# A change to a kernel

A Trainium2 kernel in raw Bass. Each change is traced through the code before it is run; then its result is given, and at the end why.

## The inputs

The reference program's inputs, by name, type and shape:

~~~text
x: float32 [3125, 128]
src: int32 [103125]
dst: int32 [103125]
edge_attr_64: float32 [103125, 64]
L0_gnn_W1: float32 [128, 128]
L0_gnn_b1: float32 [128]
L0_gnn_W2: float32 [128, 128]
L0_gnn_b2: float32 [128]
L1_gnn_W: float32 [128, 128]
L1_gnn_att: float32 [4, 32]
L2_gnn_gamma: float32 [128]
L2_gnn_beta: float32 [128]
L2_gnn_Wl: float32 [128, 256]
L2_gnn_bl: float32 [256]
L2_gnn_Wr: float32 [128, 256]
L2_gnn_br: float32 [256]
L2_gnn_att: float32 [2, 128]
L2_gnn_res_W: float32 [128, 128]
L2_gnn_bias: float32 [128]
L3_gnn_k2f_W: float32 [64, 128]
L3_gnn_Wi: float32 [128, 128]
L3_gnn_bi: float32 [128]
L3_gnn_Wj: float32 [128, 128]
L3_gnn_bj: float32 [128]
L3_gnn_res_int_W1: float32 [3, 128, 128]
L3_gnn_res_int_b1: float32 [3, 128]
L3_gnn_res_int_W2: float32 [3, 128, 128]
L3_gnn_res_int_b2: float32 [3, 128]
L3_gnn_dense_W: float32 [128, 128]
L3_gnn_dense_b: float32 [128]
L3_gnn_u: float32 [128]
L3_gnn_res_at_W1: float32 [2, 128, 128]
L3_gnn_res_at_b1: float32 [2, 128]
L3_gnn_res_at_W2: float32 [2, 128, 128]
L3_gnn_res_at_b2: float32 [2, 128]
~~~

## The kernel

This version passes the check below. Parts that the changes do not touch are left out, as marked.

~~~python
import math
from contextlib import ExitStack
import numpy as np
import concourse.bass as bass
from concourse import mybir
ALU = mybir.AluOpType
ACT = mybir.ActivationFunctionType
AX = mybir.AxisListType
F32 = mybir.dt.float32
I32 = mybir.dt.int32
BF16 = mybir.dt.bfloat16
FP16 = mybir.dt.float16
P = 128
F = 128
WIN = 20
PARTS = 3
WROWS = WIN * PARTS
HROWS = 64
SUB = 4
TILE = P * SUB
SENT = SUB - 1
RING = 4
DEEP = 6
# ... lines 24 to 27 left out
NEAR = 2.0 ** 97
CHUNK = 512
BANKS = 8
GROUP = 24
BATCH = 4
MERGED = 8
# ... lines 34 to 36 left out
HEADS2 = 2
STRIDE1 = WIN
STRIDE2 = 32
def ceil_div(a, b):
    return -(-a // b)
# ... lines 42 to 44 left out
        self.two = slot % 2
def over_tiles(eng, tiles, stages, head=1, ring=RING):
    full = tiles // ring
# ... lines 48 to 61 left out
def wait_count(eng, sem, count):
    if not isinstance(count, int) or count > 0:
        eng.wait_ge(sem, count)
# ... lines 65 to 67 left out
        self.n_nodes = ins["x"].shape[1] * P
        self.blocks = ins["x"].shape[1]
        self.tiles = ins["src_flat"].shape[0]
        self.last_stage = ExitStack()
    def sb(self, name, shape, dt=F32):
        return self.ctx.enter_context(self.nc.sbuf_tensor(name, shape, dt))
class Heads:
    def __init__(self, k, layer, heads, stride, tiles):
        self.heads, self.stride, self.cells = heads, stride, heads * stride
        self.lanes = self.cells if layer == 1 else 2 * self.cells
# ... lines 78 to 81 left out
        self.own = k.sb(f"own{layer}", [self.lanes, F if layer == 1 else heads])
        self.partial = k.partial[:, 0:self.zs * tiles * WIN].rearrange("p (z t n) -> p z t n", z=self.zs, n=WIN)
# ... lines 84 to 87 left out
    def sem(self, name):
        s = self.ctx.enter_context(self.nc.semaphore(f"{self.name}_{name}"))
        self.sems.append(s)
        return s
# ... lines 92 to 117 left out
    return out
def load_everything(k):
    nc, ins = k.nc, k.ins
# ... lines 121 to 130 stand in the diff
    k.stat = k.sb("stat", [P, B])
    k.stat2 = k.sb("stat2", [P, B])
    k.wide = k.sb("wide", [P, 2, N])
    k.cells = B * WIN
    nq = T * SUB
# ... lines 136 to 140 left out
    k.first = k.sb("first", [P, T])
    k.base = k.sb("base", [P, T])
    k.base_i = k.sb("base_i", [P, T], I32)
    k.first_i = k.base_i
    k.win_off = k.sb("win_off", [P, 1])
    k.win_step = k.sb("win_step", [P, 1])
    k.passes_i = k.sb("passes_i", [P, 1], I32)
    k.rebuild_i = k.sb("rebuild_i", [P, 1], I32)
# ... lines 149 to 158 stand in the diff
    k.soft1 = Heads(k, 1, HEADS1, STRIDE1, T)
    k.soft2 = Heads(k, 2, HEADS2, STRIDE2, T)
    k.neg_raw = k.sb("neg_raw", [P, 2])
    k.neg_top = k.sb("neg_top", [P, T])
    k.weight_sum = k.sb("weight_sum", [P, T])
    k.iota_i = k.wide[:, 0, 0:k.cells].bitcast(I32)
# ... lines 165 to 169 left out
    k.ident = k.sb("ident", [P, P])
    k.ones = k.sb("ones", [P, P])
    k.lower = k.sb("lower", [P, P])
    k.eps = k.sb("eps", [P, 1])
    k.half = k.sb("half", [P, 1])
    k.head_row = k.sb("head_row", [HEADS2, HEADS2 * P])
# ... lines 176 to 190 stand in the diff
    room = k.h[:, :, :].rearrange("p b f -> p (b f)")
    k.more_g = [room[:, i * SUB * 2 * F:(i + 1) * SUB * 2 * F].rearrange("p (j f) -> p j f", f=2 * F)
                for i in range(2)]
    k.more_pair = room[:, 2 * SUB * 2 * F:2 * SUB * 2 * F + TILE].bitcast(BF16)
    more = room[:, 2 * SUB * 2 * F + TILE:].bitcast(BF16)
# ... lines 196 to 204 left out
    k.edge_rows = [k.sb(f"edge_rows{i}", [P, TILE]) for i in range(2)]
# ... lines 206 to 211 left out
    k.parts1 = nc.dram_tensor("parts1", [N, PARTS, F], BF16).ap()
    k.parts2 = nc.dram_tensor("parts2", [N, PARTS, 2 * F], BF16).ap()
    k.local_rows = nc.dram_tensor("local_rows", [T, TILE], BF16).ap()
    k.sums = [nc.dram_tensor(f"sums{j}", [N + P, F], F32).ap() for j in range(SENT)]
# ... lines 216 to 220 left out
    matrices, rows, columns = (k.sb(name, [P, ins[name].shape[1]]) for name in ("matrices", "rows", "columns"))
# ... lines 222 to 224 left out
        at = 0
# ... lines 226 to 230 left out
    one, two = k.soft1, k.soft2
# ... lines 232 to 241 left out
    with Stage(k, "setup") as st:
        loaded, made, flat = st.sem("loaded"), st.sem("made"), st.sem("flat")
# ... lines 244 to 343 left out
    nc, T = k.nc, k.tiles
# ... lines 345 to 363 left out
    cols = k.tiles * SUB
# ... lines 365 to 382 left out
    for b, at, n in local_blocks(k):
        pe.transpose(k.bank[b][0:n, 0:P], k.local[:, at:at + n], k.ident[:, :]).then_inc(lo.turned, 1)
def copy_locals(k, act, lo):
    for b, at, n in local_blocks(k):
# ... lines 387 to 389 left out
    flat = k.local_rows.rearrange("t (j e) -> (t j) e", e=P)
    for b, at, n in local_blocks(k):
# ... lines 392 to 396 left out
    passes = ceil_div(k.n_nodes, WIN)
# ... lines 398 to 419 left out
    k.passes = nc.values_load(k.passes_i[0:1, 0:1], min_val=1, max_val=passes,
                              skip_runtime_bounds_check_because="it is 1 or the number of windows")
# ... lines 422 to 431 left out
class Rows:
    def __init__(self, weight, bias, table, parts):
        self.weight, self.bias, self.table, self.parts = weight, bias, table, parts
        self.width = weight.shape[1]
def project(k, name, src, jobs, clears=(), residual=None, late=(), fetch=()):
# ... lines 437 to 440 left out
    U, S = len(units), RING
    split = J - 1
    held = k.wide[:, :, :].rearrange("p a n -> p (a n)")
# ... lines 444 to 448 left out
    def rows(u, i):
        n = columns(u)
        kept = held[:, u * CHUNK:u * CHUNK + n] if jobs[i].table is not None else flat(u % S)[:, 0:n]
        return kept.rearrange("p (b f) -> p b f", f=width)
# ... lines 453 to 455 left out
        size = PARTS * CHUNK
# ... lines 457 to 460 left out
    with Stage(k, name) as st:
# ... lines 462 to 464 left out
        residual_ready, residual_taken, cleared = st.sem("residual_ready"), st.sem("residual_taken"), st.sem("cleared")
        pool_cleared = st.sem("pool_cleared")
        fetched = st.sem("fetched")
        with st.block() as block:
# ... lines 469 to 511 left out
            def _(act):
                for n in range(U + 2):
                    if n < U:
                        act.wait_ge(taken, n * J + split + 1)
                        wait_count(act, stored[n % S], 16 * (n // S))
                        act.copy(piece(n)[:, :, 0, :], rows(n, split)).then_inc(rounded[0], 1)
                    if 0 <= n - 1 < U:
                        act.wait_ge(cut1, n)
                        act.copy(piece(n - 1)[:, :, 1, :], rest(n - 1)).then_inc(rounded[1], 1)
                    if n - 2 >= 0:
                        act.wait_ge(cut2, n - 1)
                        act.copy(piece(n - 2)[:, :, 2, :], rest(n - 2)).then_inc(rounded[2], 1)
                if residual is not None:
                    for c, (lo, hi) in list(enumerate(cs))[1::2]:
                        act.wait_ge(residual_ready, c + 1)
                        act.activation(residual[2][:, lo:hi], k.bank[c][:, 0:hi - lo], ACT.Identity,
                                       bias=residual[1]).then_inc(residual_taken, 1)
            @block.gpsimd
# ... lines 530 to 535 stand in the diff
                    pool.tensor_tensor(rest(n), rows(n, split), piece(n)[:, :, 0, :], ALU.subtract).then_inc(cut1, 1)
                if late[1::2]:
                    pool.wait_ge(ready, U * J)
                    wait_count(pool, residual_ready, 0 if residual is None else len(cs))
                for ap, value in late[1::2]:
                    pool.memset(ap, value).then_inc(pool_cleared, 1)
                pool.wait_ge(cut1, U)
                wait_count(pool, pool_cleared, len(clears) + len(late[1::2]))
            @block.sync
            def _(sp):
                def store_rows(u):
                    lo, hi = units[u]
                    for i, job in enumerate(jobs):
                        if job.table is not None:
                            sp.wait_ge(taken, u * J + i + 1)
                            sp.dma_start(job.table[lo * P:hi * P, :].rearrange("(b p) f -> p b f", p=P),
                                         rows(u, i)).then_inc(kept, 16)
# ... lines 553 to 568 left out
def split_rows(k, name, rows, rest, parts, late=(), clears=()):
# ... lines 570 to 601 left out
        st.sems.extend(landed for landed, count in late)
def normalise(k, name, src, dst, relu=False, weigh=None, turned=None, func=None, scale=1.0, bias=0.0, total=None):
    B, cs = k.blocks, chunks(k.n_nodes)
# ... lines 605 to 609 left out
    apart, both, spread_in, var, root, offset = (room[:, (6 + i) * B:(7 + i) * B] for i in range(6))
# ... lines 611 to 717 left out
        mine = k.sources[:, t.t * SUB + j:t.t * SUB + j + 1]
# ... lines 719 to 721 left out
def gather_sems(st, ring=RING):
# ... lines 723 to 726 left out
def repeated(k, one_pass, rows=False):
# ... lines 728 to 734 left out
    nc, T, B, W = k.nc, k.tiles, k.blocks, WIN
    halves = [(at, min(P, T - at)) for at in range(0, T, P)]
    items = len(halves) * W
    held = k.acc[:, :, :].rearrange("p a n -> p (a n)").bitcast(FP16)
    more = k.h[:, :, :].rearrange("p b f -> p (b f)").bitcast(FP16)
    room = held.shape[1] // (T * SUB)
    same = [(held if w < room else more)[:, w % room * T * SUB:(w % room + 1) * T * SUB] for w in range(W)]
    spare = [k.g[i][:, :, :].rearrange("p j f -> p (j f)") for i in range(DEEP)]
    local = spare[0].bitcast(FP16)[:, 0:T * SUB]
    one = spare[0].bitcast(FP16)[:, T * SUB:T * SUB + 1]
# ... lines 745 to 753 left out
        flat = spare[2 + c // per_low].bitcast(FP16)
# ... lines 755 to 881 left out
        self.g, self.pair, self.par, self.size = g, pair, par, size
        self.t = g * GROUP
def over_groups(eng, tiles, lags, body):
    full, rest = tiles // GROUP, tiles % GROUP
    n = full + (rest > 0)
    deepest = max(lags)
    def static(g):
        return Group(g, g // 2, g % 2, GROUP if g < full else rest) if 0 <= g < n else None
    def moving(pair, par, lag):
        return Group(2 * pair + par - lag, pair - (lag - par + 1) // 2, (par - lag) % 2, GROUP)
    head = ceil_div(deepest + 2, 2)
    for g in range(2 * head):
        body(*[static(g - lag) for lag in lags])
    with eng.Fori(head, full // 2) as pair:
        for par in range(2):
            body(*[moving(pair, par, lag) for lag in lags])
    for g in range(full // 2 * 2, n + deepest):
        body(*[static(g - lag) for lag in lags])
# ... lines 900 to 950 left out
        mm = pe.matmul(bank[:, 0:k.cells], k.low_hot[slot][:, j, :], k.cell_hot[slot][:, j, :],
                       start=(j == 0), stop=(j == SUB - 1))
    return mm
def window_bases(k, eng, t, n):
    return k.nc.values_load_multi_w_load_instructions(
        k.base_i[0:1, bass.ds(t, n)], engines=[eng.engine], min_val=0, max_val=k.n_nodes - WIN,
        skip_runtime_bounds_check_because="the bases are limited to the nodes")[1]
def block_sums(k, pe, parts, g, b, lo=0, hi=None):
    hi = g.size if hi is None else hi
    out = k.bank[4 + g.par][:, lo * WIN:hi * WIN].rearrange("p (t n) -> p t n", n=WIN)
    for c in range(PARTS):
        mm = pe.matmul(out, parts[c][:, b * P:(b + 1) * P],
                       k.counts[g.par][:, lo:hi, b * WIN:(b + 1) * WIN],
                       start=(b == 0 and c == 0), stop=(b == k.blocks - 1 and c == PARTS - 1))
# ... lines 965 to 974 left out
    for lo in range(0, g.size, BATCH):
        n = min(BATCH, g.size - lo)
        for i, at in enumerate(window_bases(k, pool, g.t + lo, n)):
# ... lines 978 to 1164 left out
    for i, at in enumerate(ends):
# ... lines 1166 to 1179 left out
    last = SENT
    full = k.out.shape[0] // CHUNK
# ... lines 1182 to 1194 left out
                                                        st.sem("rows_ready"))
# ... lines 1196 to 1198 left out
            joined, out_ready, begun = st.sem("joined"), st.sem("out_ready"), st.sem("scatters_begun")
# ... lines 1200 to 1229 left out
                    def rows(t):
                        pe.wait_ge(onehot_t_ready, t.t + 1)
                        pe.wait_ge(win_loaded[t.slot], (t.rounds + 1) * 16)
                        wait_count(pe, msg_ready, t.t)
                        pe.sem_inc(products_begun, 1)
                        for j in range(SUB):
                            mm = pe.matmul(rows_bank[:, j * F:(j + 1) * F],
                                           k.onehot_t[t.two][:, j * P:(j + 1) * P],
                                           k.window[t.slot][:, 0:F], start=True, stop=True)
                        mm.then_inc(rows_ready, 1)
# ... lines 1240 to 1377 left out
    repeated(k, one_pass, rows=True)
class Part:
    def __init__(self, k, g):
        self.g, self.first = g, g * 2 * DEEP
        self.size = min(2 * DEEP, k.tiles - self.first) if isinstance(g, int) else 2 * DEEP
    def piece(self, i):
        lo = i * BATCH
# ... lines 1385 to 1387 left out
class RunningMerge:
    STEPS = 9
    def __init__(self, k, st):
        self.k, self.a, self.heads, self.cells = k, k.soft1, HEADS1, k.soft1.cells
        self.planes = k.partial[:, :].rearrange("p (z t n) -> p z t n", z=2, n=WIN)
        self.new, self.change = k.best[0:1, 0:HEADS1], k.best[0:1, HEADS1:2 * HEADS1]
        self.step, self.raised, self.scaled = st.sem("m_step"), st.sem("m_raised"), st.sem("m_scaled")
        self.rescaled, self.added = st.sem("m_rescaled"), st.sem("m_added")
# ... lines 1396 to 1413 left out
        lo, hi = part.piece(i)
# ... lines 1415 to 1434 left out
        k, cells, heads = self.k, self.cells, self.heads
        best, change = bank[:, 320:320 + heads], bank[:, 320 + heads:320 + 2 * heads]
# ... lines 1437 to 1442 left out
        k, cells, heads = self.k, self.cells, self.heads
# ... lines 1444 to 1449 left out
        k, cells, n = self.k, self.cells, part.size
# ... lines 1451 to 1460 left out
        lo, hi = part.piece(i)
        tiles = bass.ds(part.first + lo, hi - lo)
# ... lines 1463 to 1468 left out
        for i, at in zip(range(lo, hi), window_bases(k, dve, part.first + lo, hi - lo)):
# ... lines 1470 to 1474 left out
        k, cells, heads = self.k, self.cells, self.heads
# ... lines 1476 to 1481 left out
        k, half = self.k, self.k.n_nodes // 2
        act.wait_ge(self.raised, part.g + 1)
        wait_count(act, self.added, part.first)
        lo = i % 2 * half
        lanes, factor = (slice(0, P), k.small[:, 1:2]) if i < 2 else (slice(0, self.heads), k.small[0:self.heads, 2:3])
# ... lines 1487 to 1509 left out
        part, past = self.of(t, 1), self.of(t, 2)
# ... lines 1511 to 1534 left out
        last = self.parts() - 1
# ... lines 1536 to 1543 left out
        past, last = self.tail()
# ... lines 1545 to 1555 left out
        past, last = self.tail()
# ... lines 1557 to 1582 left out
    def tail_raise(self, act):
        past, last = self.tail()
# ... lines 1585 to 1587 left out
def attend(k, name, a, table, table_dst):
    gat = a.zs > 1
    width = F * a.zs
    cells, heads, stride = a.cells, a.heads, a.stride
    ring, held = (DEEP + 2, DEEP + 2) if gat else (2 * DEEP, DEEP)
# ... lines 1593 to 1595 left out
    def rows(t):
        if gat:
            return (k.g + k.more_g)[t.slot]
        both = k.g[t.slot // 2][:, :, :].rearrange("p j f -> p (j f)")
        return both[:, t.slot % 2 * TILE:(t.slot % 2 + 1) * TILE].rearrange("p (j f) -> p j f", f=F)
    def window(t):
        return windows[t.slot % held]
    def place_row(t):
        pair = pairs[t.slot % held // 2]
# ... lines 1605 to 1609 left out
    def lanes(t):
        first = t.two * cells if gat else 0
# ... lines 1612 to 1626 left out
    def top_bank(t):
        return k.bank[6][cells:cells + heads, 0:WIN]
    def weights(t):
        return k.edge_rows[t.two][:, 0:SUB * cells].rearrange("p (j c) -> p j c", c=cells)
    def raised(t):
        return k.raised[t.two][lanes(t), :]
    with Stage(k, name) as st:
        gathers_begun, rows_loaded = gather_sems(st, ring)
        loads_begun, scores_begun, turns_begun = st.sem("loads_begun"), st.sem("scores_begun"), st.sem("turns_begun")
        dst_loaded = [st.sem(f"dst_loaded{i}") for i in range(held // 2)]
        win_loaded = [st.sem(f"win_loaded{i}") for i in range(held)]
        onehot_t_ready, z_ready, slope_ready, act_ready = (st.sem("onehot_t_ready"), st.sem("z_ready"),
                                                           st.sem("slope_ready"), st.sem("act_ready"))
        score_ready, top_found, top_ready = st.sem("score_ready"), st.sem("top_found"), st.sem("top_ready")
# ... lines 1641 to 1648 stand in the diff
            @block.sync
            def _(sp):
                store_locals(k, sp, lo)
                sp.wait_ge(lo.limited, 1)
                def loads(pair):
                    ends = window_bases(k, sp, pair.t * 2, 2)
                    wait_count(sp, z_ready, pair.t * 2 + 2 - held)
                    sp.sem_inc(loads_begun, 1)
                    load_pair(k, sp, table_dst, ends, pairs, windows, dst_loaded, win_loaded, pair)
                over_tiles(sp, k.tiles // 2, [(0, loads)], head=2, ring=held // 2)
            @block.gpsimd
            def _(pool):
                for n in range(k.tiles):
# ... lines 1662 to 1667 stand in the diff
                def features(t):
                    pe.wait_ge(win_loaded[t.slot % held], (held_rounds(t) + 1) * 16)
                    pe.wait_ge(onehot_t_ready, t.t + 1)
                    wait_count(pe, act_ready, t.t - 1)
                    g = rows(t)
# ... lines 1673 to 1683 left out
                def scores(t):
# ... lines 1685 to 1695 left out
                    mm.then_inc(score_ready, 1)
                def turn(t):
                    pe.wait_ge(raised_ready, t.t + 1)
                    wait_count(pe, weight_ready, t.t if gat else t.t - 1)
                    pe.sem_inc(turns_begun, 1)
                    if merge:
                        merge.beside_turn(pe, t, merge_bank(t))
                    for j in range(SUB):
                        mm = pe.transpose(weight_bank(t)[:, j * cells:(j + 1) * cells],
                                          raised(t)[:, j * P:(j + 1) * P], k.ident[lanes(t), lanes(t)])
# ... lines 1706 to 1713 stand in the diff
                def sums(t):
                    pe.wait_ge(weight_ready, t.t + 1)
                    wait_count(pe, copied if gat else kept, t.t if gat else t.t - 1)
# ... lines 1717 to 1728 left out
                    mm.then_inc(sums_ready, 1)
# ... lines 1730 to 1778 left out
            def _(dve):
                place(k, dve, lo)
                dve.wait_ge(lo.limited, 1)
# ... lines 1782 to 1787 stand in the diff
                    make_onehot_t(k, dve, place_row(t), place_hot(t)).then_inc(onehot_t_ready, 1)
                def leaky(t):
                    for h in range(a.zs):
                        dve.wait_ge(slope_ready, t.t * a.zs + h + 1)
                        za = k.zact[t.two][:, h, :]
                        m = dve.tensor_tensor(za, za, z_bank(t, h)[:, :], ALU.max)
                    m.then_inc(act_ready, 1)
                def tops(t):
                    dve.wait_ge(score_ready, t.t + 1)
# ... lines 1797 to 1801 left out
                    if gat:
                        wait_count(dve, top_turned, t.t - 1)
                        dve.wait_ge(top_ready, t.t + 1)
                        dve.tensor_scalar(k.top_cells[lanes(t), :], a.place[lanes(t), :],
                                          k.neg_top[lanes(t), bass.ds(t.t, 1)], -1.0, ALU.mult,
                                          ALU.mult).then_inc(cells_ready, 1)
                def edge_weights(t):
                    dve.wait_ge(turned, t.t + 1)
                    if merge:
                        if t.slot == 9 and (not isinstance(t.rounds, int) or t.rounds > 0):
                            dve.wait_ge(kept, t.rounds * ring)
                        merge.read_turn(dve, t, merge_bank(t))
                    wait_count(dve, sums_ready, t.t - 1)
                    dve.tensor_copy(k.edge_rows[t.two][:, 0:SUB * cells], weight_bank(t)).then_inc(weight_ready, 1)
                    if merge:
                        merge.behind_turn(dve, t)
# ... lines 1818 to 1825 stand in the diff
                    dve.wait_ge(sums_turned, t.t + 1)
                    dve.tensor_copy(a.partial[:, :, bass.ds(t.t, 1), :].rearrange("p z t n -> p z (t n)"),
                                    turned_bank(t).rearrange(
                                        "p (z c) -> p z c", z=heads)[:, :, 0:WIN]).then_inc(kept, 1)
                if gat:
                    over_tiles(dve, k.tiles, [(3, tops), (0, onehots), (6, keep_sums), (1, leaky),
                                              (4, best_of_nodes), (4, edge_weights)], ring=ring)
                else:
                    over_tiles(dve, k.tiles, [(0, onehots), (3, tops), (4, edge_weights)], head=3, ring=ring)
                    merge.tail_reads(dve, kept)
def scale_columns(k, dve, a, out, columns, g):
    n = g.size
# ... lines 1838 to 1945 stand in the diff
    with Stage(k, "div1") as st:
        sums_turned, step, ready, taken = st.sem("sums_turned"), st.sem("step"), st.sem("ready"), st.sem("taken")
        with st.block() as block:
# ... lines 1949 to 1960 left out
            def _(dve):
                dve.wait_ge(sums_turned, 1)
                dve.tensor_scalar(k.inverse[:, :], k.bank[7][:, 0:B * heads], 1e-12, None, ALU.max).then_inc(step, 1)
# ... lines 1964 to 1974 left out
                for i, (lo, hi) in enumerate(cs):
                    x = k.x[:, lo // P:hi // P, :]
                    dve.wait_ge(taken, i + 1)
                    dve.tensor_tensor(x, x, k.wide[:, 1, lo:hi].rearrange("p (b f) -> p b f", f=F), ALU.add)
# ... lines 1979 to 1985 stand in the diff
        divided, summed, headed, finished = st.sem("divided"), st.sem("summed"), st.sem("headed"), st.sem("finished")
        with st.block() as block:
# ... lines 1988 to 2003 stand in the diff
                inverse = k.inverse[:, 0:B * heads]
                act.wait_ge(step, 3)
# ... lines 2006 to 2043 left out
def gcn_layer(k):
    nc, B, N = k.nc, k.blocks, k.n_nodes
# ... lines 2046 to 2048 left out
    own = own_rows.rearrange("p (b f) -> p b f", f=F)
# ... lines 2050 to 2052 left out
    clears = [(table[0:N, :].rearrange("(b p) f -> p b f", p=P), zeros.unsqueeze(1).to_broadcast([P, B, F]), k.zeroed)
              for table in k.sums] + [(table[N:N + P, :], zeros, k.zeroed) for table in k.sums]
    split_rows(k, "parts0", own_rows, k.wide[:, 1, :], parts,
               late=[(k.rest_loaded, 16 * len(k.late_loads))], clears=clears)
# ... lines 2057 to 2060 left out
def first_convolution(k, parts):
    units = [(lo // P, hi // P) for lo, hi in chunks(k.n_nodes)]
    U = len(units)
    rows, room, sums = k.wide[:, 0, :], k.wide[:, 1, :], k.acc[:, 0, :]
# ... lines 2065 to 2071 left out
        product_ready, shifted, scaled, turned = (st.sem("product_ready"), st.sem("shifted"), st.sem("scaled"),
                                                  st.sem("turned"))
# ... lines 2074 to 2153 left out
    top, total, inverse = k.stat, k.stat2, k.inverse[:, 0:k.blocks]
    with Stage(k, "conv2") as st:
        product_ready, shifted, topped, raised = (st.sem("product_ready"), st.sem("shifted"), st.sem("topped"),
                                                  st.sem("raised"))
# ... lines 2158 to 2217 left out
def additive_layer(k):
    normalise(k, "n1", k.x, k.h, turned=k.fa, func=ACT.Relu)
    project(k, "proj", k.fa, [Rows(k.w["L1_gnn_W"][:, :], None, k.table1, k.parts1)],
            clears=[(k.acc[:, :, :], 0.0), (k.running[:, :], NEAR)], fetch=[(k.sources[:, :], k.ins["src_edges"])])
# ... lines 2222 to 2225 left out
def gat_layer(k):
    w = k.w
    normalise(k, "n2", k.x, k.h, relu=True)
    inner = k.acc[:, 0, :].rearrange("p (b f) -> p b f", f=F)
    normalise(k, "n2i", k.h, inner, turned=k.fa, func=ACT.Relu, scale=w["L2_gnn_gamma"][:, 0:1],
# ... lines 2231 to 2238 stand in the diff
    repeated(k, one_pass, rows=True)
    divide_gat(k)
def ssp_linear(k, name, src, weight, bias, dst, residual, scratch, keep=None):
    cs = chunks(k.n_nodes)
    low, soft = scratch
    soft = keep if keep is not None else soft
    with Stage(k, name) as st:
        folded, raised, logged, soft_ready = st.sem("folded"), st.sem("raised"), st.sem("logged"), st.sem("soft_ready")
        ready, taken = st.sem("ready"), st.sem("taken")
        with st.block() as block:
            @block.scalar
            def _(act):
                act.preload_act_table_set("natural_log_exp_and_others")
                for c, (lo, hi) in enumerate(cs):
                    act.wait_ge(folded, c + 1)
                    act.activation(low[:, lo:hi], low[:, lo:hi], ACT.Exp).then_inc(raised, 1)
                    act.wait_ge(raised, c + 1)
                    act.activation(low[:, lo:hi], low[:, lo:hi], ACT.Ln, bias=k.half[:, 0:1],
                                   scale=0.5).then_inc(logged, 1)
# ... lines 2258 to 2288 left out
def ssp_chain(k, name, layers, soft, shifted):
# ... lines 2290 to 2304 left out
    with Stage(k, name) as st:
        pool_capped, capped, raised, logged = (st.sem("pool_capped"), st.sem("capped"), st.sem("raised"),
# ... lines 2307 to 2379 left out
def load_sources(k):
# ... lines 2381 to 2384 left out
    N = k.n_nodes
# ... lines 2386 to 2413 left out
def collect_sums(k):
    B, units = k.blocks, [(lo // P, hi // P) for lo, hi in chunks(k.n_nodes)]
    held = [k.wide[:, 0, :], k.wide[:, 1, :], k.acc[:, 1, :]]
# ... lines 2417 to 2419 left out
    with Stage(k, "coll") as st:
        loaded = [[st.sem(f"loaded{u}_{n}") for n in range(SENT)] for u in range(len(units))]
        turned, added = st.sem("turned"), st.sem("added")
        with st.block() as block:
# ... lines 2424 to 2440 left out
            def _(dve):
                for u, (lo, hi) in enumerate(units):
                    dve.wait_ge(turned, u + 1)
                    mine = nodes[:, :, lo:hi]
                    dve.scalar_tensor_tensor(out=mine, in0=k.bank[u][:, 0:(hi - lo) * P].rearrange(
                        "f (b p) -> f p b", p=P), scalar=-LN2, in1=mine, op0=ALU.add, op1=ALU.add).then_inc(added, 1)
def interaction_layer(k):
    w = k.w
    normalise(k, "n3", k.x, k.h, turned=k.fa, func=ACT.Relu)
# ... lines 2450 to 2456 stand in the diff
    layers = []
    for l in range(k.deep["int"]):
        layers.append(Layer(k, f"L3_gnn_res_int_W1{l}", f"L3_gnn_res_int_b1{l}", m, mid, None))
        layers.append(Layer(k, f"L3_gnn_res_int_W2{l}", f"L3_gnn_res_int_b2{l}", mid, m, m))
    layers.append(Layer(k, "L3_gnn_dense_W", "L3_gnn_dense_b", m, k.fa, k.fa))
# ... lines 2462 to 2465 left out
def store_nodes(k):
    n, units = k.out.shape[0], [(lo // P, hi // P) for lo, hi in chunks(k.n_nodes)]
    full = n // P
    with Stage(k, "out") as st:
        turned, added, stored = st.sem("turned"), st.sem("added"), st.sem("stored")
# ... lines 2471 to 2510 left out
def kernel(**inputs):
# ... lines 2512 to 2516 left out
    x, src, dst, attr = (arrays.pop(name) for name in ("x", "src", "dst", "edge_attr_64"))
# ... lines 2518 to 2559 left out
    ins = {name: nc.dram_tensor(f"in_{name}", a.shape, _mybir.dt.from_np(a.dtype), kind="ExternalInput").ap()
# ... lines 2561 to 2565 left out
~~~

## The check

Each version is built for the chip and then run in the instruction-level simulator with its race detector on. The run must end, and the outputs must be finite and agree with the reference within bounds. A version can fail by a data race, a semaphore race, a deadlock, NaN or inf, wrong values, a read of memory that it has not written, or a refusal by the build. The simulator fills memory that was never written with NaN and refuses most reads of bytes that still belong to an earlier tile. The race detector takes semaphore waits and drains, with what follows from them, as order. Queue order serves between TensorE's matmuls and transposes, except in the row-tile case below; on another engine it does not order a compute instruction's write after an earlier compute instruction's read, whatever the distance. It also counts as data races, when nothing orders them, two engines on one PSUM bank and 32-partition quadrant, reads included; two matmuls from different row tiles of one tiling mode into one bank and quadrant; and two Pool instructions in which different Q7 cores both read or both write the same 16 partitions, the cores being counted from each operand's start partition. A wait on an engine's compute instruction covers its earlier compute instructions. Most reads of SBUF or PSUM bytes last written under another tensor's name are refused, padding included.

## Change 1, to the kernel above

~~~diff
--- before.py
+++ after.py
@@ -121,10 +121,12 @@
     B, T, N = k.blocks, k.tiles, k.n_nodes
     k.bank = [k.ctx.enter_context(nc.psum_tensor(f"bank{i}", [P, CHUNK], F32)) for i in range(BANKS)]
     k.x = k.sb("x_nm", [P, B, F])
-    k.h = k.sb("h_nm", [P, B, F])
-    k.fab = k.sb("fm_ab", [P, 2, N])
+    k.arena = k.sb("arena", [P, 3 * N])
+    k.h = k.arena[:, 0:N].rearrange("p (b f) -> p b f", f=F)
+    k.four = k.sb("four", [P, 4, N])
+    k.acc, k.fab = k.four[:, 0:2, :], k.four[:, 2:4, :]
     k.fa, k.fb = k.fab[:, 0, :], k.fab[:, 1, :]
-    k.acc = k.sb("acc", [P, 2, N])
+    k.planes, k.more_planes = k.four[:, 0:3, :], k.arena[:, :].rearrange("p (z n) -> p z n", z=3)
     k.partial = k.sb("partial", [P, HEADS2 * T * WIN])
     k.inv_sqrt_deg_nm = k.sb("inv_sqrt_deg_nm", [P, B])
     k.scores = k.partial[:, N:N + 4 * T * SUB]
@@ -149,10 +151,11 @@
     k.spare = k.sb("spare", [P, 1])
     k.small = k.sb("small", [P, 16])
     k.picked = k.sb("picked", [P, 3 * SUB])
-    k.node_top = k.fa[0:HEADS2, :]
+    flat = k.wide[:, :, :].rearrange("p a n -> p (a n)")
+    k.node_top = flat[0:HEADS2, 2 * GROUP * WIN:2 * GROUP * WIN + N]
+    k.tops = [flat[0:HEADS2, i * GROUP * WIN:(i + 1) * GROUP * WIN] for i in range(2)]
     k.sum_lanes = slice(32, 32 + HEADS2)
     k.node_sum = k.fa[k.sum_lanes, :]
-    k.rows = k.wide[:, :, :].rearrange("p a n -> p (a n)")[:, 0:T * WIN]
     k.best = k.sb("best", [1, 2 * HEADS1])
     k.running = k.sb("running", [1, HEADS1])
     k.inverse = k.sb("inverse", [P, B * HEADS1])
@@ -176,15 +179,24 @@
     k.head_mask = k.sb("head_mask", [F, HEADS1])
     k.idx = [k.sb(f"idx{i}", [P, SUB], I32) for i in range(RING)]
     spare = k.wide[:, :, :].rearrange("p a n -> p (a n)")[:, 2 * N - (DEEP - RING) * SUB * 2 * F:]
-    k.g = [k.sb(f"gathered{i}", [P, SUB, 2 * F])[:, :, :] for i in range(RING)] + [
+    ring = SUB * 2 * F
+    k.ring_at = [N + i * ring for i in range(RING + 1)]
+    k.g = [k.arena[:, at:at + ring].rearrange("p (j f) -> p j f", f=2 * F) for at in k.ring_at[0:RING]] + [
         spare[:, i * SUB * 2 * F:(i + 1) * SUB * 2 * F].rearrange("p (j f) -> p j f", f=2 * F)
         for i in range(DEEP - RING)]
     k.msg = [k.sb(f"msg{i}", [P, SUB, F]) for i in range(2)]
-    k.dst_pair = [k.sb(f"dst_pair{i}", [P, 2 * TILE], BF16) for i in range(DEEP // 2)]
+    pair_at = [k.ring_at[RING] + i * TILE for i in range(DEEP // 2 + 1)]
+    hot_at = [pair_at[DEEP // 2] + i * TILE // 2 for i in range(DEEP // 2 + 1)]
+    assert hot_at[DEEP // 2] == 3 * N
+    k.dst_pair = [k.arena[:, at:at + TILE].bitcast(BF16) for at in pair_at[0:DEEP // 2]]
     k.dst_row = [k.dst_pair[i // 2][:, i % 2 * TILE:(i % 2 + 1) * TILE] for i in range(DEEP)]
-    k.onehot_t = [k.sb(f"onehot_t{i}", [P, TILE], BF16) for i in range(DEEP // 2)]
+    k.onehot_t = [k.arena[:, at:at + TILE // 2].bitcast(BF16) for at in hot_at[0:DEEP // 2]]
     k.window = [k.sb(f"window{i}", [P, 2 * F], BF16) for i in range(DEEP)]
-    k.zact = [k.sb(f"zact{i}", [P, 2, TILE]) for i in range(2)]
+    zacts = k.sb("zact", [P, 4 * TILE])
+    k.zact = [zacts[:, i * 2 * TILE:(i + 1) * 2 * TILE].rearrange("p (h e) -> p h e", h=2) for i in range(2)]
+    scaled = 3 * GROUP * WIN
+    k.scaled = [held[:, 0:scaled].rearrange("p (z n) -> p z n", z=3) for held in (spare, zacts)]
+    k.lowered = [held[0:HEADS2, scaled:scaled + GROUP * WIN] for held in (spare, zacts)]
     k.raised = [k.msg[i][:, :, :].rearrange("p j f -> p (j f)") for i in range(2)]
     k.tile_rows = [k.sb(f"tile_rows{i}", [k.soft2.cells, F]) for i in range(2)]
     k.top_cells = k.sb("top_cells", [P, WIN])
@@ -530,6 +542,7 @@
             def _(pool):
                 for ap, value in clears:
                     pool.memset(ap, value).then_inc(pool_cleared, 1)
+                wait_count(pool, pool_cleared, len(clears))
                 for n in range(U):
                     pool.wait_ge(rounded[0], n + 1)
                     wait_count(pool, rounded[2], n + 1 - S)
@@ -1641,8 +1654,8 @@
         raised_ready, turned, weight_ready = st.sem("raised_ready"), st.sem("turned"), st.sem("weight_ready")
         sums_ready, kept = st.sem("sums_ready"), st.sem("kept")
         copied, sums_turned = st.sem("copied"), st.sem("sums_turned")
-        cells_ready, top_turned, top_kept, best = (st.sem("cells_ready"), st.sem("top_turned"),
-                                                   st.sem("top_kept"), st.sem("best"))
+        cells_ready, top_turned, best, cleared = (st.sem("cells_ready"), st.sem("top_turned"), st.sem("best"),
+                                                  st.sem("cleared"))
         lo = Locals(st)
         merge = None if gat else RunningMerge(k, st)
         with st.block() as block:
@@ -1662,6 +1675,20 @@
                     t = Tile(n, n % ring, n // ring)
                     wait_count(pool, sums_ready, n + 1 - ring)
                     gather(k, pool, table, rows(t), gathers_begun, rows_loaded, t)
+                if gat:
+                    assert k.tiles % ring == 2 and ring == DEEP + 2
+                    n, at = k.n_nodes, k.ring_at
+                    pool.wait_ge(sums_ready, k.tiles - 6)
+                    pool.memset(k.arena[:, at[2]:at[4]], 0.0).then_inc(cleared, 1)
+                    pool.wait_ge(sums_ready, k.tiles - 2)
+                    pool.memset(k.arena[:, 0:n], 0.0).then_inc(cleared, 1)
+                    pool.wait_ge(score_ready, k.tiles)
+                    pool.memset(k.arena[:, at[4]:3 * n], 0.0).then_inc(cleared, 1)
+                    pool.wait_ge(sums_ready, k.tiles - 1)
+                    pool.memset(k.arena[:, at[0]:at[1]], 0.0).then_inc(cleared, 1)
+                    pool.wait_ge(sums_ready, k.tiles)
+                    pool.memset(k.arena[:, at[1]:at[2]], 0.0).then_inc(cleared, 1)
+                    pool.wait_ge(cleared, 5)
             @block.tensor
             def _(pe):
                 turn_locals(k, pe, lo)
@@ -1706,8 +1733,7 @@
                     mm.then_inc(turned, 1)
                 def turn_top(t):
                     pe.wait_ge(cells_ready, t.t + 1)
-                    wait_count(pe, best, t.t)
-                    wait_count(pe, top_kept, t.t)
+                    pe.wait_ge(best, t.t + 1)
                     pe.sem_inc(turns_begun, 1)
                     pe.matmul(top_bank(t), a.own[lanes(t), :], k.top_cells[lanes(t), :], start=True,
                               stop=True).then_inc(top_turned, 1)
@@ -1782,6 +1808,8 @@
                 if merge:
                     dve.wait_ge(lo.turned, len(local_blocks(k)))
                     dve.memset(k.partial[:, k.tiles * WIN:2 * k.tiles * WIN], 0.0)
+                else:
+                    dve.memset(k.node_top, -NEAR).then_inc(best, 1)
                 def onehots(t):
                     wait_count(dve, score_ready, t.t + 1 - len(places))
                     dve.wait_ge(dst_loaded[t.slot % held // 2], (held_rounds(t) + 1) * 16)
@@ -1818,8 +1846,7 @@
                 def best_of_nodes(t):
                     at = window_base(k, dve, t)
                     dve.wait_ge(top_turned, t.t + 1)
-                    dve.tensor_copy(k.rows[0:heads, bass.ds(t.t * WIN, WIN)], top_bank(t)).then_inc(top_kept, 1)
-                    wait_count(dve, best, t.t)
+                    dve.wait_ge(best, t.t + 1)
                     m = k.node_top[:, bass.ds(at, WIN)]
                     dve.tensor_tensor(m, m, top_bank(t), ALU.max).then_inc(best, 1)
                 def keep_sums(t):
@@ -1838,108 +1865,123 @@
     return dve.tensor_tensor(out[0:a.lanes, 0:n * WIN].rearrange("p (t n) -> p t n", n=WIN),
                              columns[0:a.lanes, bass.ds(g.t, n)].unsqueeze(2).to_broadcast([a.lanes, n, WIN]),
                              a.place[:, :].unsqueeze(1).to_broadcast([a.lanes, n, WIN]), ALU.mult)
-def tiles_of(flat, g):
-    return flat[:, bass.ds(g.t * WIN, g.size * WIN)]
 def merge_gat(k):
-    a, heads, cells = k.soft2, HEADS2, k.soft2.cells
-    flat = k.rows[0:heads, :]
-    half = GROUP // 2
+    a, heads, share = k.soft2, HEADS2, GROUP // 2
+    batch = share // 2
+    full, rest = k.tiles // GROUP, k.tiles % GROUP
+    assert rest % 2 == 0
+    total = full * share + rest // 2
     with Stage(k, "gatm") as st:
-        lowered, raised, sums_ready = [st.sem(f"lowered{i}") for i in range(2)], st.sem("raised"), st.sem("sums_ready")
-        spread_ready, scaled, rows_ready = st.sem("spread_ready"), st.sem("scaled"), st.sem("rows_ready")
-        added, rows_added, adds_begun = st.sem("added"), st.sem("rows_added"), st.sem("adds_begun")
-        def row_sums(g):
+        columns_ready, tops_ready, tops_kept = st.sem("columns_ready"), st.sem("tops_ready"), st.sem("tops_kept")
+        lowered, raised = [st.sem(f"lowered{i}") for i in range(2)], st.sem("raised")
+        spread_ready, scaled = st.sem("spread_ready"), st.sem("scaled")
+        added = [st.sem(f"added{i}") for i in range(2)]
+        joined = st.sem("joined")
+        def top_columns(g):
+            return k.edge_rows[g.par]
+        def sum_columns(g):
             return k.raised[g.par]
-        def kept_rows(g):
-            return k.zact[g.par][k.sum_lanes, 1, :]
-        def lower(eng, g, i, at):
-            m = flat[:, bass.ds((g.t + i) * WIN, WIN)]
-            return eng.tensor_tensor(m, m, k.node_top[:, bass.ds(at, WIN)], ALU.subtract)
-        def own_tiles(g, lo, hi):
-            return (0, 0) if g is None else (min(lo, g.size), min(hi, g.size))
-        def lower_and_add(eng, now, past, first, last, lowered, add):
-            lo, hi = own_tiles(now, first, last)
-            size = 0 if past is None else past.size
-            share = MERGED // 2
-            for b in range(0, GROUP // MERGED):
-                adds = range(b * MERGED, min((b + 1) * MERGED, size))
-                lowers = range(min(lo + b * share, hi), min(lo + (b + 1) * share, hi))
-                ends = window_bases(k, eng, past.t + b * MERGED, len(adds)) if adds else []
-                tops = window_bases(k, eng, now.t + lowers.start, len(lowers)) if lowers else []
-                for i in range(MERGED):
-                    if i < len(adds):
-                        add(adds[i], ends[i])
-                    if i % 2 == 0 and i // 2 < len(lowers):
-                        m = lower(eng, now, lowers[i // 2], tops[i // 2])
-                        if lowers[i // 2] == hi - 1:
-                            m.then_inc(lowered, 1)
-            if now is not None and lo == hi:
-                eng.sem_inc(lowered, 1)
+        def lower_and_add(eng, now, past, side, planes):
+            for lo in range(0, share, batch):
+                lowers = range(0, 0) if now is None else range(lo, min(lo + batch, now.size // 2))
+                adds = range(0, 0) if past is None else range(lo, min(lo + batch, past.size // 2))
+                tops = window_bases(k, eng, now.t + side * now.size // 2 + lo, len(lowers)) if lowers else []
+                ends = window_bases(k, eng, past.t + side * past.size // 2 + lo, len(adds)) if adds else []
+                for n in range(batch):
+                    if n < len(adds):
+                        i = side * past.size // 2 + adds[n]
+                        wait_count(eng, added[side], past.g * share + adds[n])
+                        w = planes[:, :, bass.ds(ends[n], WIN)]
+                        eng.tensor_tensor(w, w, k.scaled[past.par][:, :, i * WIN:(i + 1) * WIN],
+                                          ALU.add).then_inc(added[side], 1)
+                    if n < len(lowers):
+                        i = side * now.size // 2 + lowers[n]
+                        if lowers[n] == 0:
+                            eng.wait_ge(tops_kept, now.g + 1)
+                            wait_count(eng, scaled, now.g - 1)
+                        m = eng.tensor_tensor(k.lowered[now.par][:, i * WIN:(i + 1) * WIN],
+                                              k.tops[now.par][:, i * WIN:(i + 1) * WIN],
+                                              k.node_top[:, bass.ds(tops[n], WIN)], ALU.add)
+                        if lowers[n] == now.size // 2 - 1:
+                            m.then_inc(lowered[side], 1)
         with st.block() as block:
             @block.vector
             def _(dve):
-                def spread_and_add(now, past):
+                def spread_and_add(ahead, now, past):
                     if past is not None:
                         n = past.size * WIN
+                        out = k.scaled[past.par]
                         dve.wait_ge(spread_ready, past.g + 1)
-                        wait_count(dve, rows_added, past.t - GROUP)
-                        dve.tensor_tensor(kept_rows(past)[:, 0:n], tiles_of(flat, past),
-                                          k.bank[4 + past.par][0:heads, 0:n], ALU.mult).then_inc(rows_ready, 1)
+                        wait_count(dve, added[0], (past.g - 1) * share)
+                        wait_count(dve, added[1], (past.g - 1) * share)
+                        dve.tensor_tensor(out[k.sum_lanes, 2, 0:n], k.lowered[past.par][:, 0:n],
+                                          k.bank[4 + past.par][0:heads, 0:n], ALU.mult)
                         for h in range(heads):
-                            p = a.partial[:, h, bass.ds(past.t, past.size), :].rearrange("p t n -> p (t n)")
-                            m = dve.tensor_tensor(p, p, k.bank[h * 2 + past.par][:, 0:n], ALU.mult)
+                            m = dve.tensor_tensor(out[:, h, 0:n],
+                                                  a.partial[:, h, bass.ds(past.t, past.size), :].rearrange(
+                                                      "p t n -> p (t n)"),
+                                                  k.bank[h * 2 + past.par][:, 0:n], ALU.mult)
                         m.then_inc(scaled, 1)
-                    if now is not None:
-                        wait_count(dve, spread_ready, now.g - 1)
-                        scale_columns(k, dve, a, row_sums(now), k.weight_sum, now).then_inc(sums_ready, 1)
+                    if ahead is not None:
+                        wait_count(dve, tops_ready, ahead.g - 1)
+                        wait_count(dve, spread_ready, ahead.g - 1)
+                        scale_columns(k, dve, a, top_columns(ahead), k.neg_top, ahead)
+                        scale_columns(k, dve, a, sum_columns(ahead), k.weight_sum, ahead).then_inc(columns_ready, 1)
                     if past is not None:
                         dve.wait_ge(scaled, past.g + 1)
-                        dve.sem_inc(adds_begun, 1)
-                    def add(i, at):
-                        wait_count(dve, added, past.t + i)
-                        w = k.acc[:, :, bass.ds(at, WIN)]
-                        dve.tensor_tensor(w, w, a.partial[:, :, bass.ds(past.t + i, 1), :].rearrange(
-                            "p z t n -> p z (t n)"), ALU.add).then_inc(added, 1)
-                    lower_and_add(dve, now, past, 0, half, lowered[0], add)
-                over_groups(dve, k.tiles, (0, 2), spread_and_add)
+                    lower_and_add(dve, now, past, 0, k.planes)
+                over_groups(dve, k.tiles, (0, 1, 3), spread_and_add)
+                dve.wait_ge(added[0], total)
+                dve.wait_ge(added[1], total)
+                size = 3 * k.n_nodes // ceil_div(k.n_nodes, WIN)
+                mine = k.planes.rearrange("p z n -> p (z n)")
+                with dve.Fori(0, k.passes) as n:
+                    cols = bass.ds(n * size, size)
+                    dve.tensor_tensor(mine[:, cols], mine[:, cols], k.arena[:, cols], ALU.add).then_inc(joined, 1)
+                    dve.wait_ge(joined, n + 1)
+                    dve.tensor_tensor(k.arena[:, cols], k.arena[:, cols], k.arena[:, cols], ALU.subtract)
             @block.scalar
             def _(act):
-                def raise_tops(now):
-                    if now is None:
-                        return
-                    act.wait_ge(lowered[0], now.g + 1)
-                    act.wait_ge(lowered[1], now.g + 1)
-                    m = tiles_of(flat, now)
-                    act.activation(m, m, ACT.Exp).then_inc(raised, 1)
-                over_groups(act, k.tiles, (0,), raise_tops)
+                def keep_and_raise(ahead, now):
+                    if ahead is not None:
+                        n = ahead.size * WIN
+                        act.wait_ge(tops_ready, ahead.g + 1)
+                        for eng_lowered in lowered:
+                            wait_count(act, eng_lowered, ahead.g - 1)
+                        act.copy(k.tops[ahead.par][:, 0:n], k.bank[6 + ahead.par][0:heads, 0:n]).then_inc(tops_kept, 1)
+                    if now is not None:
+                        m = k.lowered[now.par][:, 0:now.size * WIN]
+                        act.wait_ge(lowered[0], now.g + 1)
+                        act.wait_ge(lowered[1], now.g + 1)
+                        act.activation(m, m, ACT.Exp, scale=-1.0).then_inc(raised, 1)
+                over_groups(act, k.tiles, (0, 1), keep_and_raise)
             @block.tensor
             def _(pe):
-                def spreads(now):
-                    if now is None:
-                        return
-                    n = now.size * WIN
-                    pe.wait_ge(raised, now.g + 1)
-                    pe.wait_ge(sums_ready, now.g + 1)
-                    wait_count(pe, scaled, now.g - 1)
-                    for h in range(heads):
-                        pe.matmul(k.bank[h * 2 + now.par][:, 0:n], k.head_row[:, h * P:(h + 1) * P],
-                                  tiles_of(flat, now), start=True, stop=True)
-                    pe.matmul(k.bank[4 + now.par][0:heads, 0:n], a.own[:, :], row_sums(now)[0:a.lanes, 0:n],
-                              start=True, stop=True).then_inc(spread_ready, 1)
-                over_groups(pe, k.tiles, (0,), spreads)
+                def spreads(ahead, now):
+                    if ahead is not None:
+                        n = ahead.size * WIN
+                        pe.wait_ge(columns_ready, ahead.g + 1)
+                        wait_count(pe, tops_kept, ahead.g - 1)
+                        pe.matmul(k.bank[6 + ahead.par][0:heads, 0:n], a.own[:, :],
+                                  top_columns(ahead)[0:a.lanes, 0:n], start=True, stop=True).then_inc(tops_ready, 1)
+                    if now is not None:
+                        n = now.size * WIN
+                        pe.wait_ge(raised, now.g + 1)
+                        wait_count(pe, scaled, now.g - 1)
+                        for h in range(heads):
+                            pe.matmul(k.bank[h * 2 + now.par][:, 0:n], k.head_row[:, h * P:(h + 1) * P],
+                                      k.lowered[now.par][:, 0:n], start=True, stop=True)
+                        pe.matmul(k.bank[4 + now.par][0:heads, 0:n], a.own[:, :], sum_columns(now)[0:a.lanes, 0:n],
+                                  start=True, stop=True).then_inc(spread_ready, 1)
+                over_groups(pe, k.tiles, (0, 1), spreads)
             @block.gpsimd
             def _(pool):
-                def rows(now, past):
+                def second_half(now, past):
                     if past is not None:
-                        pool.wait_ge(rows_ready, past.g + 1)
-                    def add(i, at):
-                        wait_count(pool, rows_added, past.t + i)
-                        z = k.node_sum[:, bass.ds(at, WIN)]
-                        pool.tensor_tensor(z, z, kept_rows(past)[:, i * WIN:(i + 1) * WIN],
-                                           ALU.add).then_inc(rows_added, 1)
-                    lower_and_add(pool, now, past, half, GROUP, lowered[1], add)
-                over_groups(pool, k.tiles, (0, 2), rows)
-                pool.wait_ge(rows_added, k.tiles)
+                        pool.wait_ge(scaled, past.g + 1)
+                    lower_and_add(pool, now, past, 1, k.more_planes)
+                over_groups(pool, k.tiles, (1, 3), second_half)
+                pool.wait_ge(added[1], total)
 def divide_additive(k):
     B, heads, c = k.blocks, HEADS1, F // HEADS1
     cs = chunks(k.n_nodes)
@@ -1979,7 +2021,6 @@
 def divide_gat(k):
     B, heads = k.blocks, HEADS2
     cs = chunks(k.n_nodes)
-    srcs = [k.acc[:, 0, :], k.acc[:, 1, :], k.fb]
     shares = k.wide[:, 1, :]
     with Stage(k, "div2") as st:
         sums_turned, step, ready = st.sem("sums_turned"), st.sem("step"), st.sem("ready")
@@ -1988,16 +2029,22 @@
             @block.tensor
             def _(pe):
                 for b in range(B):
-                    mm = pe.transpose(k.bank[7][:, b * heads:(b + 1) * heads], k.node_sum[:, b * P:(b + 1) * P],
-                                      k.ident[k.sum_lanes, k.sum_lanes])
+                    out, cols = k.bank[7][:, b * heads:(b + 1) * heads], slice(b * P, (b + 1) * P)
+                    pe.matmul(out, k.node_sum[:, cols], k.ident[k.sum_lanes, k.sum_lanes], start=True, stop=False)
+                    mm = pe.matmul(out, k.more_planes[k.sum_lanes, 2, cols], k.ident[k.sum_lanes, k.sum_lanes],
+                                   start=False, stop=True)
                 mm.then_inc(sums_turned, 1)
                 for i, (lo, hi) in enumerate(cs):
                     wait_count(pe, divided, i - 1)
                     wait_count(pe, headed, i - 1)
-                    for n, src in enumerate(srcs):
+                    for n in range(heads):
                         for b in range(lo // P, hi // P):
-                            mm = pe.transpose(k.bank[n * 2 + i % 2][:, b * P - lo:(b + 1) * P - lo],
-                                              src[:, b * P:(b + 1) * P], k.ident[:, :])
+                            out, cols = k.bank[n * 2 + i % 2][:, b * P - lo:(b + 1) * P - lo], slice(b * P, (b + 1) * P)
+                            pe.matmul(out, k.acc[:, n, cols], k.ident[:, :], start=True, stop=False)
+                            pe.matmul(out, k.more_planes[:, n, cols], k.ident[:, :], start=False, stop=True)
+                    for b in range(lo // P, hi // P):
+                        mm = pe.transpose(k.bank[heads * 2 + i % 2][:, b * P - lo:(b + 1) * P - lo],
+                                          k.fb[:, b * P:(b + 1) * P], k.ident[:, :])
                     mm.then_inc(ready, 1)
             @block.scalar
             def _(act):
@@ -2231,8 +2278,8 @@
               bias=w["L2_gnn_beta"][:, 0:1], total=k.x)
     project(k, "sides", k.fa, [Rows(w["L2_gnn_Wl"][:, :], w["L2_gnn_bl"][:, :], k.table2, None),
                                Rows(w["L2_gnn_Wr"][:, :], w["L2_gnn_br"][:, :], None, k.parts2)],
-            clears=[(k.acc[:, :, :], 0.0), (k.weight_sum[:, :], 0.0)], residual=(w["L2_gnn_res_W"][:, :], w["L2_gnn_bias"][:, 0:1], k.fb),
-            late=[(k.node_sum, 0.0), (k.node_top, -NEAR)])
+            clears=[(k.acc[:, :, :], 0.0), (k.weight_sum[:, :], 0.0), (k.neg_top[:, :], 0.0)], residual=(w["L2_gnn_res_W"][:, :], w["L2_gnn_bias"][:, 0:1], k.fb),
+            late=[(k.node_sum, 0.0)])
     def one_pass():
         attend(k, "gat", k.soft2, k.table2, k.parts2)
         merge_gat(k)
@@ -2450,7 +2497,8 @@
     scratch = (k.wide[:, 0, :], k.wide[:, 1, :])
     m = k.acc[:, 0, :]
     ssp_linear(k, "xi", k.fa, w["L3_gnn_Wi"][:, :], w["L3_gnn_bi"][:, 0:1], m, None, scratch, keep=k.fb)
-    project(k, "xj", k.fb, [Rows(w["L3_gnn_Wj"][:, :], w["L3_gnn_bj"][:, :], None, k.parts1)])
+    project(k, "xj", k.fb, [Rows(w["L3_gnn_Wj"][:, :], w["L3_gnn_bj"][:, :], None, k.parts1)],
+            clears=[(pair[HROWS:P, :], 0.0) for pair in k.dst_pair])
     scatter_filtered(k, k.parts1)
     collect_sums(k)
     mid = k.acc[:, 1, :]
~~~

### Trace

1. Hunks in order.
 - `arena` [P,3N] takes `h`, ring slots 0 to 3, three `dst_pair` and three `onehot_t`; `four` [P,4,N] takes `acc` and `fab`. `planes` and `more_planes` are three-plane views.
 - `node_top` moves from `fa` to `wide` and `tops` is new there; `k.rows` goes.
 - `zact` becomes one tensor; `scaled` and `lowered` lie in `spare` and `zacts`.
 - `project`: Pool waits on its own clears.
 - `attend`: `top_kept` goes, `cleared` comes; five Pool memsets; `best` gains one count from a `node_top` memset.
 - `merge_gat`: rewritten with lags (0,1,3), (0,1), (1,3) and banks 0 to 7.
 - `divide_gat`: pairs of accumulating matmuls.
 - `gat_layer` clears `neg_top`; `interaction_layer` clears `pair[HROWS:P]`.

2. Arena layout. `ring` = 4*2*128 = 1024, so `ring_at` = N, N+1024, ..., N+4096. Pairs of 512 words start at N+4096 and hots of 256 at N+5632; `hot_at[3]` = N+6400. The assertion fixes N = 3200. Old space: 3200 + 4*1024 + 3*512 + 3*256 = 9600 words, exactly 3N. The rest is regrouped without growth, so space is unchanged.

3. Views in `wide` (6400 words). `spare` starts at 6400-2048 = 4352. `tops` take 0:480 and 480:960, `node_top` 960:4160. `scaled` takes 0:1440 and `lowered` 1440:1920 of each 2048-word holder. Nothing overlaps.

4. Do the five memsets in `attend` hit live ring slots? T mod 8 = 2, so tiles T-2 and T-1 sit in slots 0 and 1, T-8 and T-7 in 2 and 3, T-4 and T-3 in 6 and 7.
 - `sums_ready >= T-6` finishes tile T-7, which frees at[2]:at[4].
 - `>= T-2` finishes T-3, which frees `more_g` in `h` and the slot 6/7 pair and windows there.
 - `score_ready >= T` frees pairs and one-hots: DVE itself reuses a one-hot on `score_ready`.
 - `>= T-1` frees slot 0 and `>= T` slot 1.
 The pieces 0:n, at[0]:at[1], at[1]:at[2], at[2]:at[4], at[4]:3n cover all 9600 words, and `pool.wait_ge(cleared, 5)` ends them. Gather and window load DMAs were waited for by PE, and the pair load DMAs by DVE ahead of its one-hots, before the sums, so they are ordered too.

5. `best`. The memset gives 1. At t=0 `turn_top` waits for 1. `best_of_nodes(0)` waits for 1 and raises to 2; tile 1 waits for 2, hence also for the read of the top bank by tile 0. The last tile waits for T. The removed `top_kept` guarded only the removed copy.

6. Can the `node_top` memset meet something in `wide` at the start of `attend`? DVE has passed `lo.limited`. The homes of `k.local` and of the turned local rows are in left-out lines. Nothing printed puts them in `wide`; this stays open.
 Resetting per pass: earlier passes' accumulators were never rescaled even with the old persistent maximum, so node sets of different passes had to be disjoint already. The reset changes nothing then.

7. Signs in the merge. `neg_top` through `place` and `own` gives -top; `lowered` = -top + node_top; Exp with scale -1 gives exp(top - node_top). `own` now contracts 128 lanes. The other half of `neg_top` is zero by the new clear, so no stale lane enters.

8. Merge order, trip g on DVE: ahead g, now g-1, past g-3.
 - Past waits `spread_ready >= g-2`: PE issues spreads(g-3) on trip g-2.
 - Columns g wait for `tops_ready`, `spread_ready >= g-1`: spreads(g-2) needs lowers from DVE trip g-1 only.
 - Lowers of g-1 wait `tops_kept >= g` and `scaled >= g-2`; the latter is the count after group g-3, issued in this same trip.
 - Pool trip g waits `scaled >= g-2`, supplied by DVE trip g. No cycle closes.
 First trip: g=0 makes columns only; g=1 lowers group 0; g=3 scales and adds group 0. Last: n+2 for lag 3, covered by `n + deepest`.

9. Reuse. `scaled[par]` for group g is rewritten after `added[0]` and `added[1]` >= (g-1)*12, which is all adds through g-2. `lowered[par]` is rewritten after `scaled` of g-2; that increment follows the DVE product that read it, and DVE had waited on PE's spread. `tops[par]` waits both `lowered`. Banks 0 to 5 wait `scaled`, banks 6 and 7 wait `tops_kept`. Each add waits for every earlier add of its side, so overlapping windows are safe. DVE adds to `four`, Pool to `arena`: separate memory. A rest group of size r uses halves of r/2, even by the assertion; `total` = full*12 + r/2 agrees.
 The head grew to 3, so six static groups are unrolled. T is not printed. Old `k.rows` needed T*20 <= 4352 to miss `spare`, and `scores` needs 3200+16T <= 40T, so T is 138 to 210 in steps of 8. At 138 the six static groups of the head and the tail, which starts at group 4, would overlap.

10. Plane 2 of `scaled` is written only in lanes 32:34, while adds read all 128. The other lanes hold gathered rows of slots 4 and 5, or `zact` values: written, same tensor name, finite. The garbage goes to lanes of `fa` and `arena` plane 2 that nobody reads as sums; `node_sum` lanes get the true product.

11. Join loop. size = 9600 // 160 = 60, exact, so 160 passes cover everything. With one pass only columns 0:60 move and become zero; the sum of both planes is the same. Add reads arena, then `wait_ge(joined, n+1)` precedes the subtract. Pool's adds were waited for by `added[1] >= total`. In many passes nothing is lost before the next memset.

12. `divide_gat`. The first matmul has start, the second accumulates on the same 128x128 columns. As the Trainium skill's PSUM page states, a start clears the bank's bits but not data, so closing one block before opening the next is safe. For the denominators both operands begin at partition 32, one row tile in bank 7. Whether hidden lines of this stage write `h` is not visible.

13. `project`: the added wait has 3 increments for 3 clears in both new calls, then the end wait is 3 + 0. With one `late` entry, `late[1::2]` is empty. The `xj` clears make the upper halves of three pairs zero before the scatter; they had become sums planes.

14. Weighing. No printed line gives a fault. The riskiest new access is Pool's clearing and accumulation in `arena` over live ring slots; `pool.wait_ge(sums_ready, ...)` with T mod 8 = 2 closes it. What remains is hidden: the early `node_top` memset in `wide`, and T. The forecast is a pass, with a data race as the next likely.

Verdict before the run: it passes the check (chance of passing: 68 in 100).

### Result

The version passed the check. It also gave the right result on a Trainium2 chip.

## Why change 1 passed

A near version failed with a data race:

~~~text
RaceCondition: Serialization hazard (Pool instruction with Q7 core 0 writing SBUF partitions 64-79 then Pool instruction with Q7 core 4 writing SBUF partitions 64-79): the earlier instruction is Pool instruction #2336 and engine Pool is only synchronized with Pool instructions through #2333 when the current instruction issues; two Q7 cores both reading, or both writing, the same 16 SBUF partitions at the same time can corrupt data and hang the Pool engine (seen on trn2 hardware). Make the Pool engine wait for the earlier instruction's completion before it issues the current one.
Earlier instruction:
[cut]
~~~

From that version to this one:

~~~diff
--- before.py
+++ after.py
@@ -543,4 +543,5 @@
                 for ap, value in clears:
                     pool.memset(ap, value).then_inc(pool_cleared, 1)
+                wait_count(pool, pool_cleared, len(clears))
                 for n in range(U):
                     pool.wait_ge(rounded[0], n + 1)
~~~

The easiest place to break is `project(k, "xj", ...)`. Its new `clears=[(pair[HROWS:P, :], 0.0) for pair in k.dst_pair]` gives Pool three memsets that start at partition 64. Q7 cores are counted from the operand's start, so core 0 writes partitions 64-79. Pool's next compute instruction, `pool.tensor_tensor(rest(n), ...)`, covers partitions from 0, so there core 4 writes 64-79. Different addresses do not help: the rule concerns two cores writing the same 16 partitions. It comes from the message and the check's text. The Trainium skill's GPSIMD page adds that consecutive Pool instructions are not a barrier between the cores.

The other printed clears start at partition 0, so their cores agree with the subtraction's. The three new memsets agree among themselves.

`wait_count(pool, pool_cleared, len(clears))` makes Pool wait for three completions before the loop. The near version lacks just this line. Its message names core 0 then core 4 on 64-79, with Pool synchronized through #2333 and the earlier instruction #2336. The pair is likely the last memset and the first subtraction; the instruction text is cut. The semaphore wait on `rounded` before the first subtraction covers other engines' work, not these memsets.

The trace in hindsight. Step 13 decided it, but only in part: it counted "3 increments for 3 clears" correctly and never asked why the wait is there. The start at `HROWS` = 64 against the subtraction's start at 0 was missed, so step 14 named the `arena` memsets as the riskiest access instead. The layout sum (9600 words, N = 3200), the merge counts and the join size 60 recount as written. Step 6 rested on left-out lines for the place of the local rows and inferred that node sets are disjoint between passes; step 12 left hidden writes of `h` open; step 9 left T = 138 open. The pass settles these only for the tested inputs: no race or wrong value arose there.

To carry over. When a Pool memset on a partition slice that starts above 0 is put before Pool work that starts at partition 0, compare the Q7 cores of both operands and find the completion wait between them, even where the addresses are disjoint.
